# Per-batch prologue of self-attention: V projection moved to four other PSUM banks and interleaved with the first six score tiles, their row maxima and exponentials

A Trainium2 kernel in raw Bass, reviewed for correctness before it was run.

## The reference

~~~python
import numpy as np
import jax
import jax.numpy as jnp
def _softmax(x, axis=-1):
    return jax.nn.softmax(x, axis=axis)
def _gelu(x):
    return jax.nn.gelu(x, approximate=True)
def _silu(x):
    return jax.nn.silu(x)
def _sigmoid(x):
    return jax.nn.sigmoid(x)
def _layernorm(x, axis=-1, eps=1e-05):
    m = jnp.mean(x, axis=axis, keepdims=True)
    v = jnp.var(x, axis=axis, keepdims=True)
    return (x - m) / jnp.sqrt(v + eps)
def _scatter_add(tgt, idx, src, axis=0):
    return tgt.at[idx].add(src)
def _segment_sum(src, seg, n):
    return jax.ops.segment_sum(src, seg, n)
kernel_name = 'mk_xattn_seq_d1_seqx_r4_9a088f'
def setup_inputs(seed: int=0):
    np.random.seed(seed)
    _w = jnp.asarray
    def _rec_inputs():
        import jax
        import jax.numpy as jnp
        _rk = jax.random.key(seed)
        x = 7.22e-05 + 1 * jax.random.normal(jax.random.fold_in(_rk, 1), (2, 1024, 256), jnp.float32)
        _lenS = 1024 - jax.random.randint(jax.random.fold_in(_rk, 7), (2,), 0, max(1, 1024 // 4) + 1, jnp.int32)
        _lenS2 = 64 - jax.random.randint(jax.random.fold_in(_rk, 8), (2,), 0, max(1, 64 // 4) + 1, jnp.int32)
        _ctx_768P = jax.random.normal(jax.random.fold_in(_rk, 11), (2, 16, 192), jnp.float32)
        _ctx_768c = jax.random.dirichlet(jax.random.fold_in(_rk, 511), 0.3 * jnp.ones((16,), jnp.float32), (2, 64))
        _ctx_768t = jnp.einsum('bsk,bkd->bsd', _ctx_768c, _ctx_768P)
        _ctx_768t = _ctx_768t * jax.lax.rsqrt(jnp.mean(jnp.square(_ctx_768t)) + 1e-12) * 0.953939
        ctx_768 = -0.00055796 + 0.999787 * (_ctx_768t + 0.3 * jax.random.normal(jax.random.fold_in(_rk, 611), (2, 64, 192), jnp.float32))
        return (x, ctx_768)
    x, ctx_768 = _rec_inputs()
    def _L0_xattn_setup():
        import jax, jax.numpy as jnp
        import numpy as np
        D_MODEL = 256
        D_COND = 192
        N_HEADS = 16
        D_HEAD = 64
        D_ATTN = N_HEADS * D_HEAD
        D_FF = 4 * D_MODEL
        def _layernorm(x, g, b, eps=1e-05):
            mu = jnp.mean(x, axis=-1, keepdims=True)
            var = jnp.var(x, axis=-1, keepdims=True)
            return (x - mu) * jax.lax.rsqrt(var + eps) * g + b
        def _attention(xq, xkv, wq, wk, wv, wo, bo):
            B, S, _ = xq.shape
            T = xkv.shape[1]
            q = (xq @ wq).reshape(B, S, N_HEADS, D_HEAD)
            k = (xkv @ wk).reshape(B, T, N_HEADS, D_HEAD)
            v = (xkv @ wv).reshape(B, T, N_HEADS, D_HEAD)
            scale = D_HEAD ** (-0.5)
            attn = jnp.einsum('bihd,bjhd->bhij', q, k) * scale
            attn = jax.nn.softmax(attn, axis=-1)
            out = jnp.einsum('bhij,bjhd->bihd', attn, v).reshape(B, S, D_ATTN)
            return out @ wo + bo
        key = jax.random.key(seed)
        ks = jax.random.split(key, 16)
        B, S, T = (8, 256, 64)
        n = jax.random.normal
        inp = {'x': n(ks[0], (B, S, D_MODEL), jnp.float32), 'cond_emb': n(ks[1], (B, T, D_COND), jnp.float32), 'ln1_g': jnp.ones((D_MODEL,), jnp.float32), 'ln1_b': jnp.zeros((D_MODEL,), jnp.float32), 'ln2_g': jnp.ones((D_MODEL,), jnp.float32), 'ln2_b': jnp.zeros((D_MODEL,), jnp.float32), 'ln3_g': jnp.ones((D_MODEL,), jnp.float32), 'ln3_b': jnp.zeros((D_MODEL,), jnp.float32), 'sa_wq': n(ks[2], (D_MODEL, D_ATTN), jnp.float32) * D_MODEL ** (-0.5), 'sa_wk': n(ks[3], (D_MODEL, D_ATTN), jnp.float32) * D_MODEL ** (-0.5), 'sa_wv': n(ks[4], (D_MODEL, D_ATTN), jnp.float32) * D_MODEL ** (-0.5), 'sa_wo': n(ks[5], (D_ATTN, D_MODEL), jnp.float32) * D_ATTN ** (-0.5), 'sa_bo': jnp.zeros((D_MODEL,), jnp.float32), 'ca_wq': n(ks[6], (D_MODEL, D_ATTN), jnp.float32) * D_MODEL ** (-0.5), 'ca_wk': n(ks[7], (D_COND, D_ATTN), jnp.float32) * D_COND ** (-0.5), 'ca_wv': n(ks[8], (D_COND, D_ATTN), jnp.float32) * D_COND ** (-0.5), 'ca_wo': n(ks[9], (D_ATTN, D_MODEL), jnp.float32) * D_ATTN ** (-0.5), 'ca_bo': jnp.zeros((D_MODEL,), jnp.float32), 'ff_w1': n(ks[10], (D_MODEL, 2 * D_FF), jnp.float32) * D_MODEL ** (-0.5), 'ff_b1': jnp.zeros((2 * D_FF,), jnp.float32), 'ff_w2': n(ks[11], (D_FF, D_MODEL), jnp.float32) * D_FF ** (-0.5), 'ff_b2': jnp.zeros((D_MODEL,), jnp.float32)}
        return inp
    _L0_xattn_all = _L0_xattn_setup()
    _L0_xattn_in = {k: v for k, v in _L0_xattn_all.items() if k in ('ln1_g', 'ln1_b', 'ln2_g', 'ln2_b', 'ln3_g', 'ln3_b', 'sa_wq', 'sa_wk', 'sa_wv', 'sa_wo', 'sa_bo', 'ca_wq', 'ca_wk', 'ca_wv', 'ca_wo', 'ca_bo', 'ff_w1', 'ff_b1', 'ff_w2', 'ff_b2')}
    del _L0_xattn_all
    return {'x': x, 'ctx_768': ctx_768, 'L0_xattn_ln1_g': _L0_xattn_in['ln1_g'], 'L0_xattn_ln1_b': _L0_xattn_in['ln1_b'], 'L0_xattn_ln2_g': _L0_xattn_in['ln2_g'], 'L0_xattn_ln2_b': _L0_xattn_in['ln2_b'], 'L0_xattn_ln3_g': _L0_xattn_in['ln3_g'], 'L0_xattn_ln3_b': _L0_xattn_in['ln3_b'], 'L0_xattn_sa_wq': _L0_xattn_in['sa_wq'], 'L0_xattn_sa_wk': _L0_xattn_in['sa_wk'], 'L0_xattn_sa_wv': _L0_xattn_in['sa_wv'], 'L0_xattn_sa_wo': _L0_xattn_in['sa_wo'], 'L0_xattn_sa_bo': _L0_xattn_in['sa_bo'], 'L0_xattn_ca_wq': _L0_xattn_in['ca_wq'], 'L0_xattn_ca_wk': _L0_xattn_in['ca_wk'], 'L0_xattn_ca_wv': _L0_xattn_in['ca_wv'], 'L0_xattn_ca_wo': _L0_xattn_in['ca_wo'], 'L0_xattn_ca_bo': _L0_xattn_in['ca_bo'], 'L0_xattn_ff_w1': _L0_xattn_in['ff_w1'], 'L0_xattn_ff_b1': _L0_xattn_in['ff_b1'], 'L0_xattn_ff_w2': _L0_xattn_in['ff_w2'], 'L0_xattn_ff_b2': _L0_xattn_in['ff_b2']}
def reference(x, ctx_768, L0_xattn_ln1_g, L0_xattn_ln1_b, L0_xattn_ln2_g, L0_xattn_ln2_b, L0_xattn_ln3_g, L0_xattn_ln3_b, L0_xattn_sa_wq, L0_xattn_sa_wk, L0_xattn_sa_wv, L0_xattn_sa_wo, L0_xattn_sa_bo, L0_xattn_ca_wq, L0_xattn_ca_wk, L0_xattn_ca_wv, L0_xattn_ca_wo, L0_xattn_ca_bo, L0_xattn_ff_w1, L0_xattn_ff_b1, L0_xattn_ff_w2, L0_xattn_ff_b2):
    import jax
    import jax.numpy as jnp
    def _L0_xattn_ref(x, cond_emb, ln1_g, ln1_b, ln2_g, ln2_b, ln3_g, ln3_b, sa_wq, sa_wk, sa_wv, sa_wo, sa_bo, ca_wq, ca_wk, ca_wv, ca_wo, ca_bo, ff_w1, ff_b1, ff_w2, ff_b2):
        import jax, jax.numpy as jnp
        import numpy as np
        D_MODEL = 256
        D_COND = 192
        N_HEADS = 16
        D_HEAD = 64
        D_ATTN = N_HEADS * D_HEAD
        D_FF = 4 * D_MODEL
        def _layernorm(x, g, b, eps=1e-05):
            mu = jnp.mean(x, axis=-1, keepdims=True)
            var = jnp.var(x, axis=-1, keepdims=True)
            return (x - mu) * jax.lax.rsqrt(var + eps) * g + b
        def _attention(xq, xkv, wq, wk, wv, wo, bo):
            B, S, _ = xq.shape
            T = xkv.shape[1]
            q = (xq @ wq).reshape(B, S, N_HEADS, D_HEAD)
            k = (xkv @ wk).reshape(B, T, N_HEADS, D_HEAD)
            v = (xkv @ wv).reshape(B, T, N_HEADS, D_HEAD)
            scale = D_HEAD ** (-0.5)
            attn = jnp.einsum('bihd,bjhd->bhij', q, k) * scale
            attn = jax.nn.softmax(attn, axis=-1)
            out = jnp.einsum('bhij,bjhd->bihd', attn, v).reshape(B, S, D_ATTN)
            return out @ wo + bo
        h = _layernorm(x, ln1_g, ln1_b)
        x = _attention(h, h, sa_wq, sa_wk, sa_wv, sa_wo, sa_bo) + x
        h = _layernorm(x, ln2_g, ln2_b)
        x = _attention(h, cond_emb, ca_wq, ca_wk, ca_wv, ca_wo, ca_bo) + x
        h = _layernorm(x, ln3_g, ln3_b)
        p = h @ ff_w1 + ff_b1
        a, gate = (p[..., :D_FF], p[..., D_FF:])
        h = a * jax.nn.gelu(gate, approximate=False) @ ff_w2 + ff_b2
        return h + x
    x = _L0_xattn_ref(x, ctx_768, L0_xattn_ln1_g, L0_xattn_ln1_b, L0_xattn_ln2_g, L0_xattn_ln2_b, L0_xattn_ln3_g, L0_xattn_ln3_b, L0_xattn_sa_wq, L0_xattn_sa_wk, L0_xattn_sa_wv, L0_xattn_sa_wo, L0_xattn_sa_bo, L0_xattn_ca_wq, L0_xattn_ca_wk, L0_xattn_ca_wv, L0_xattn_ca_wo, L0_xattn_ca_bo, L0_xattn_ff_w1, L0_xattn_ff_b1, L0_xattn_ff_w2, L0_xattn_ff_b2)
    return x
_drawn_inputs = setup_inputs
def setup_inputs(seed=0):
    import zlib
    import numpy as np
    out = dict(_drawn_inputs(seed))
    spreads = {'L0_xattn_ln1_g': (1.0, 0.2),
     'L0_xattn_ln1_b': (0.0, 0.1),
     'L0_xattn_ln2_g': (1.0, 0.2),
     'L0_xattn_ln2_b': (0.0, 0.338),
     'L0_xattn_ln3_g': (1.0, 0.2),
     'L0_xattn_ln3_b': (0.0, 0.1),
     'L0_xattn_sa_bo': (0.0, 0.1),
     'L0_xattn_ca_bo': (0.0, 0.1),
     'L0_xattn_ff_b1': (0.0, 0.1),
     'L0_xattn_ff_b2': (0.0, 0.1)}
    factors = {}
    for name, (base, spread) in spreads.items():
        noise = np.random.default_rng([zlib.crc32(name.encode()), seed]).standard_normal(out[name].shape)
        drawn = base * np.exp(spread * noise) if base else spread * noise
        out[name] = jnp.asarray(drawn.astype(out[name].dtype))
    for name, factor in factors.items():
        out[name] = (out[name] * factor).astype(out[name].dtype)
    return out
~~~

## The kernel before

This version passed the check below.

Parts that the change does not touch are left out, as marked.

~~~python
from contextlib import ExitStack
import concourse.bass as bass
from concourse import mybir
F32 = mybir.dt.float32
F32R = mybir.dt.float32r
ALU = mybir.AluOpType
ACT = mybir.ActivationFunctionType
AX = mybir.AxisListType.X
ds = bass.ds
P = 128
BANK = 512
EPS = 1e-5
def build_block(nc, x, cond, ln1_g, ln1_b, ln2_g, ln2_b, ln3_g, ln3_b, sa_wq, sa_wk, sa_wv, sa_wo, sa_bo,
                ca_wq, ca_wk, ca_wv, ca_wo, ca_bo, ff_w1, ff_b1, ff_w2, ff_b2, out):
    B, S, D = x.shape
    T, DC = cond.shape[1:]
    DA = sa_wq.shape[1]
    FF = ff_w2.shape[0]
    DH = 64
    NH = DA // DH
    NP = NH // 2
    NT = S // P
    KD = D // P
    NF = FF // P
    UP = 4
    NU = NP * UP
    UT = 4
    NPT = 4
    SCALE = float(DH) ** -0.5
    assert (B, S, D, T, DC, DA, FF) == (2, 1024, 256, 64, 192, 1024, 1024)
    with ExitStack() as ctx:
        def sb(name, shape, dt=F32):
            return ctx.enter_context(nc.sbuf_tensor(name, shape, dt))
        def sem(name):
            return ctx.enter_context(nc.semaphore(name))
        X = sb("X", [P, NT, D])
        hT = [sb("hT_hi", [P, KD, S], F32R), sb("hT_lo", [P, KD, S], F32R)]
        PR = sb("PR", [P, 2, UT, S])
        PT = [sb("PT_hi", [P, NPT, BANK], F32R), sb("PT_lo", [P, NPT, BANK], F32R)]
        QKT = sb("QKT", [P, 4, S], F32R)
        QKS = sb("QKS", [P, 6, S], F32R)
        VS = [sb(f"VS{h}", [P, NT, P], F32R) for h in range(2)]
        VX = sb("VX", [P, NT, P], F32R)
        WV_hi = sb("WV_hi", [P, KD, DA], F32R)
        OT = [sb("OT_hi", [P, BANK], F32R), sb("OT_lo", [P, BANK], F32R)]
# ... lines 46 to 62 left out
        nmax = sb("nmax", [P, 4])
        den = sb("den", [P, 2, UT])
        rden = sb("rden", [P, 2, UT])
        cmax = sb("cmax", [P, 2, NH])
        csum = sb("csum", [P, 2, NH])
        crec = sb("crec", [P, 2, NH])
        M_d = nc.dram_tensor("scratch_m", [2, B, P, KD, DA], F32, kind="Internal").ap()
        VW_d = nc.dram_tensor("scratch_vw", [2, B, P, NP, D], F32, kind="Internal").ap()
        V_d = nc.dram_tensor("scratch_v", [NH, P, NT, P], F32, kind="Internal").ap()
        SC = [ctx.enter_context(nc.psum_tensor(f"SC{i}", [P, 2 * BANK], F32)) for i in range(2)]
        TP = [ctx.enter_context(nc.psum_tensor(f"TP{i}", [P, BANK], F32)) for i in range(2)]
        PV = ctx.enter_context(nc.psum_tensor("PV", [P, BANK], F32))
        MISC = ctx.enter_context(nc.psum_tensor("MISC", [P, BANK], F32))
        prf = PR[:, :, :, :].rearrange("p a b n -> p (a b) n")
        z = PR[:, 0, 0:2, :].rearrange("p a n -> p (a n)").rearrange("p (t d) -> p t d", d=D)
        h32 = PR[:, 0, 2:4, :]
        wk_a, wk_b, wv_a, wv_b = prf[:, 0, :], prf[0:DC - P, 1, :], prf[:, 2, :], prf[0:DC - P, 3, :]
        kblk = prf[:, 4:6, :].rearrange("p a n -> p (a n)").rearrange("p (n b c) -> p n b c", n=NP, b=B)
        vblk = prf[:, 6:8, :].rearrange("p a n -> p (a n)").rearrange("p (n b c) -> p n b c", n=NP, b=B)
        caq = prf[:, 0:2, :]
        wqT = prf[:, 2:4, :].rearrange("p a n -> p (a n)").rearrange("p (n c) -> p n c", c=D)
        E = [PR[:, 1, i, :] for i in range(4)]
        G = [PR[:, 1, 2, i * BANK:(i + 1) * BANK] for i in range(2)]
        U32 = [PR[:, 1, 3, i * BANK:(i + 1) * BANK] for i in range(2)]
        XN = PR[:, 1, 0:2, :].rearrange("p a n -> p (a n)").rearrange("p (t d) -> p t d", d=D)
        HB = [[SC[0][:, 0:BANK], SC[0][:, BANK:2 * BANK]], [PV[:, :], MISC[:, :]]]
        WV = [WV_hi, QKS[:, 4:6, :]]
        vstage = [VS[0][:, :, :], VS[1][:, :, :], VX[:, :, :], QKS[:, 3, :].rearrange("p (k c) -> p k c", c=P)]
        NV = 2 * NT
        Mx = [QKT[:, 0:2, :], QKT[:, 2:4, :]]
        vwf = QKS[:, 0:4, :].rearrange("p a n -> p (a n)").rearrange("p (l n d) -> p l n d", l=2, d=D)
        VWx = [vwf[:, 0], vwf[:, 1]]
        m_x = sem("m_x"); x_free = sem("x_free"); m_out = sem("m_out"); m_cst = sem("m_cst"); m_cnd = sem("m_cnd")
        m_kv = sem("m_kv"); m_caq = sem("m_caq"); m_cao = sem("m_cao"); m_scr = [sem(f"m_scr{i}") for i in range(4)]
        m_w = sem("m_w"); m_wo = [sem("m_wo0"), sem("m_wo1")]; m_f = [sem("m_f0"), sem("m_f1")]
        m_qk = [sem("m_qk0"), sem("m_qk1")]; m_q1 = [sem("m_q10"), sem("m_q11")]; m_v = [sem("m_v0"), sem("m_v1")]
        m_m = sem("m_m"); m_vw = sem("m_vw")
        waited = sem("waited")
        p_id = sem("p_id"); p_blk = sem("p_blk")
        p_w = sem("p_w"); p_wo = [sem("p_wo0"), sem("p_wo1")]; p_f = sem("p_f"); p_wh = sem("p_wh")
        p_xb = sem("p_xb"); p_cn = sem("p_cn")
        s_pre = sem("s_pre"); d_pre = sem("d_pre"); a_pre = sem("a_pre")
        d_st = sem("d_st"); d_mv = sem("d_mv"); a_sd = sem("a_sd"); d_rs = sem("d_rs"); d_z = sem("d_z")
        s_tr = sem("s_tr"); d_h = sem("d_h"); a_hh = sem("a_hh"); d_hl = sem("d_hl")
        s_sc = sem("s_sc"); d_max = sem("d_max"); a_exp = sem("a_exp"); d_rd = sem("d_rd")
        s_pt = sem("s_pt"); a_ph = sem("a_ph"); d_pl = sem("d_pl"); s_pv = sem("s_pv")
        a_oh = sem("a_oh"); d_ol = sem("d_ol"); s_op = sem("s_op"); d_x = sem("d_x")
        s_qkv = sem("s_qkv"); a_qkv = sem("a_qkv"); d_qkv = sem("d_qkv")
        p_wv = sem("p_wv"); s_v = sem("s_v"); a_v = sem("a_v"); d_v = sem("d_v"); m_vst = [sem(f"m_vst{i}") for i in range(4)]
        s_cs = sem("s_cs"); d_cm = sem("d_cm"); d_cs = sem("d_cs"); a_ce = sem("a_ce")
        d_csum = sem("d_csum"); d_cr = sem("d_cr"); s_ct = sem("s_ct"); a_ch = sem("a_ch"); d_cl = sem("d_cl")
        s_co = sem("s_co"); d_cx = sem("d_cx")
        s_ff = sem("s_ff"); a_g = sem("a_g"); d_u = sem("d_u"); a_uh = sem("a_uh"); d_ul = sem("d_ul")
        s_w2 = sem("s_w2"); d_fx = sem("d_fx")
        TERMS = [(0, 0), (0, 1), (1, 0)]
        PROJ = [("q", 0), ("k", 0), ("k", 1), ("q", 1)]
        NQ = len(PROJ)
        CHUNKS = 16
# ... lines 121 to 125 left out
        def _(sp):
# ... lines 127 to 140 left out
            def place_k(h):
                r = slice(64 * h, 64 * h + 64)
                move(QKS[0:64, 3 * h + 1:3 * h + 3, :], QKT[r, 2:4, :], m_qk[h])
                move(QKS[64:128, 3 * h + 1:3 * h + 3, :], QKT[r, 2:4, :], m_qk[h])
            def load_v(h, p):
# ... lines 146 to 180 left out
            with sp.Fori(0, B) as b:
                def moves(p, first, last):
# ... lines 183 to 193 left out
                    if last:
                        return
                    wait_apart(sp, d_qkv, NQ * (g + 1) + 3)
                    wait_apart(sp, s_sc, UT * (U0 + 2))
                    place_k(0)
                    place_q(0, 0, m_qk[0])
                    wait_apart(sp, d_qkv, NQ * (g + 1) + 4)
                    place_q(0, 1, m_q1[0])
                    wait_apart(sp, s_sc, UT * (U0 + 4))
                    place_k(1)
                    place_q(1, 0, m_qk[1])
# ... lines 205 to 210 left out
                def load_wo_next(h, p):
                    nxt = p + 1
                    load_wo(h, nxt % NP if isinstance(nxt, int) else nxt)
                wait_apart(sp, d_qkv, NQ * (b * NP) + NQ)
                place_k(0)
                place_q(0, 0, m_qk[0])
# ... lines 217 to 236 left out
                for h in range(2):
                    wait_apart(sp, m_qk[h], 64 * (b + 1) * NP)
                    wait_apart(sp, m_q1[h], 32 * (b + 1) * NP)
                for l in range(2):
                    move(Mx[l], M_d[l, ds(b, 1)].rearrange("a p k n -> p (a k) n"), m_m)
                wait_apart(sp, s_sc, UT * NU * (b + 1))
                for l in range(2):
                    move(VWx[l], VW_d[l, ds(b, 1)].rearrange("a p n d -> p (a n) d"), m_vw)
# ... lines 245 to 254 left out
        def _(pool):
# ... lines 256 to 294 left out
            with pool.Fori(0, B) as b:
                def add_bias(i, r):
# ... lines 297 to 301 left out
                    nc.gpsimd.tensor_tensor(X[:, rows, :], (XN if i == 0 else X)[:, rows, :],
                                            bias_row[:, i:i + 1, :].to_broadcast([P, 4, D]), ALU.add).then_inc(p_xb, 1)
                def split_wo(h, p, count):
                    g = b * NP + p
# ... lines 306 to 311 left out
                def split_w(p, count):
                    g = b * NP + p
                    pool.wait_ge(m_w, 32 * (g + 1))
                    wait_apart(pool, s_qkv, NQ * g)
                    split(w_raw[:, :, :, :], w_s[0][:, :, :, :], w_s[1][:, :, :, :], count).then_inc(p_w, 1)
                per_b = 3 * NP + 4
# ... lines 318 to 329 left out
                pool.wait_ge(m_w, 32 * ((b + 1) * NP + 1))
                wait_apart(pool, s_qkv, NQ * (b + 1) * NP)
                split(w_raw[:, :, :, :], w_s[0][:, :, :, :], w_s[1][:, :, :, :], base + 3 * NP).then_inc(p_w, 1)
                add_bias(1, 0)
                for t in range(NT):
                    C = b * NT + t
# ... lines 336 to 350 left out
        def _(pe):
# ... lines 352 to 354 left out
            nc.tensor.transpose(MISC[:, 0:P], cnd[:, 0:P], ident[:, :])
            nc.tensor.transpose(MISC[0:DC - P, P:2 * P], cnd[:, P:DC], ident[:, :]).then_inc(s_pre, 1)
            pe.wait_ge(d_pre, 1)
            pe.wait_ge(m_kv, 64)
# ... lines 359 to 374 left out
            for i in range(16):
# ... lines 376 to 380 left out
                for a in range(2):
                    o = bank[:, 256 * a:256 * a + 256]
                    if i < 8:
                        k, n = i // 4, 2 * (i % 4) + a
                        last = mm(o, wqT[:, n, k * P:(k + 1) * P], kblk[:, n, :, :], start=True, stop=True)
                    else:
                        last = mm(o, vblk[:, i - 8, a, :], X[:, i - 8, :], start=True, stop=True)
                last.then_inc(s_pre, 1)
# ... lines 389 to 395 left out
            with pe.Fori(0, B) as b:
                def project(n, bank):
                    kind, half = PROJ[n]
                    m = "qk".index(kind)
                    for c, (l, r) in enumerate(TERMS):
                        for k in range(KD):
                            last = mm(bank[:, :], w_s[l][:, m, k, :], hT[r][:, k, half * BANK:(half + 1) * BANK],
                                      start=(c == 0 and k == 0), stop=(c == 2 and k == KD - 1))
                    last.then_inc(s_qkv, 1)
                def scores(tau):
                    h, qt = tau // 8 % 2, tau % 8
                    for half in range(2):
                        for l in range(2):
                            last = mm(SC[tau % 2][:, half * BANK:(half + 1) * BANK], QKS[:, 3 * h, qt * P:(qt + 1) * P],
                                      QKS[:, 3 * h + 1 + l, half * BANK:(half + 1) * BANK], start=(l == 0), stop=(l == 1))
                    last.then_inc(s_sc, 1)
                def attend(U, s, j):
                    h = s // 2
                    pe.wait_ge(d_pl, NT * U + j + 1)
                    for l in range(2):
                        last = mm(PV[:, :], VS[h][:, j, :], PT[l][:, j % NPT, :], start=(j == 0 and l == 0),
                                  stop=(j == NT - 1 and l == 1))
                    last.then_inc(s_pv, 1)
                def project_out(U, h, k):
                    for i in (2 * k, 2 * k + 1):
                        for c, (l, r) in enumerate(TERMS):
                            last = mm(MISC[:, D * (i % 2):D * (i % 2) + D], OT[l][:, i * P:(i + 1) * P],
                                      wo_s[h][r][:, :], start=(c == 0), stop=(c == 2))
                    last.then_inc(s_op, 1)
                for r in range(2):
                    transpose_h(3 * b, r)
                pe.wait_ge(d_hl, 4 * (3 * b) + 4)
                pe.wait_ge(p_w, b * NP + 1)
                for n in range(NQ):
                    project(n, (MISC, PV, TP[0], TP[1])[n])
                pe.wait_ge(p_f, 4 + b * CHUNKS)
                for i in range(NV):
                    bank = (SC[0][:, 0:BANK], SC[0][:, BANK:2 * BANK], SC[1][:, 0:BANK], SC[1][:, BANK:2 * BANK])[i % 4]
                    if i >= 4:
                        pe.wait_ge(d_v, b * NV + i - 3)
                    for c, (l, r) in enumerate(TERMS):
                        for k in range(KD):
                            last = mm(bank, hT[l][:, k, i // 2 * P:(i // 2 + 1) * P], WV[r][:, k, i % 2 * BANK:(i % 2 + 1) * BANK],
                                      start=(c == 0 and k == 0), stop=(c == 2 and k == KD - 1))
                    last.then_inc(s_v, 1)
                pe.wait_ge(d_v, NV * (b + 1))
                pe.wait_ge(m_qk[0], 64 * (b * NP + 1))
                for tau in range(6):
                    if tau == 4:
                        pe.wait_ge(m_q1[0], 32 * (b * NP + 1))
                    if tau >= 2:
                        pe.wait_ge(a_exp, UT * NU * b + tau - 1)
                    scores(tau)
                def pair(p, first, last):
                    g, U0 = b * NP + p, b * NU + p * UP
                    for s in range(UP):
                        U = U0 + s
                        for jj in range(NT // 2):
                            if jj == 0:
                                pe.wait_ge(a_exp, UT * U + UT)
                            for j in (2 * jj, 2 * jj + 1):
                                if not (first and s == 0 and j < 2):
                                    pe.wait_ge(d_pl, NT * U + j - 1)
                                for i in range(UT):
                                    tr = nc.tensor.transpose(TP[j % 2][:, i * P:(i + 1) * P],
                                                             PR[:, s % 2, i, j * P:(j + 1) * P], ident[:, :])
                                tr.then_inc(s_pt, 1)
                            if jj == 0 and not (first and s == 0):
                                attend(U - 1, (s - 1) % UP, NT - 2)
                                attend(U - 1, (s - 1) % UP, NT - 1)
                            if jj == 1:
                                if s % 2 == 0:
                                    pe.wait_ge(m_v[s // 2], 16 * (g + 1))
                                if not (first and s == 0):
                                    pe.wait_ge(d_ol, U)
                            if jj >= 1:
                                attend(U, s, 2 * jj - 2)
                                attend(U, s, 2 * jj - 1)
                            tau = UT * s + 6 + jj
                            if not (last and tau >= 16):
                                pe.wait_ge(a_exp, UT * U0 + tau - 1)
                                if tau in (8, 16):
                                    pe.wait_ge(m_qk[tau // 8 % 2], 64 * (g + tau // 8))
                                if tau in (12, 20) or first and tau == 6:
                                    pe.wait_ge(m_q1[tau // 8 % 2], 32 * (g + max(tau // 8, 1)))
                                scores(tau)
                            if jj in (0, 3) and s < 2 and not last:
                                n = 2 * s + jj // 3
# ... lines 484 to 487 left out
                                elif n > 0:
                                    pe.wait_ge(d_qkv, NQ * (g + 1) + n)
                                project(n, MISC)
                            if jj in (1, 2) and not (first and s == 0):
                                if jj == 1:
                                    if s % 2 == 1:
                                        pe.wait_ge(p_wo[s // 2], g + 1)
                                    if s < 3 and not last:
                                        pe.wait_ge(d_qkv, NQ * (g + 1) + (1, 3, 4)[s])
                                    else:
                                        pe.wait_ge(d_x, 2 * U - 2)
                                else:
                                    pe.wait_ge(d_x, 2 * U - 1)
                                project_out(U - 1, (s - 1) % UP // 2, jj - 1)
# ... lines 502 to 505 left out
                UE = (b + 1) * NU
# ... lines 507 to 515 left out
                for t in range(NT + 3):
                    C = b * NT + t
# ... lines 518 to 521 left out
                    if t in (0, NT // 2):
                        pe.wait_ge(d_hl, 4 * L2 + (2 if t == 0 else 4))
                    if t == NT + 2:
                        transpose_h(L3, 0)
# ... lines 526 to 566 left out
                for r in range(2):
                    pe.wait_ge(d_hl, 4 * L3 + 2 * r + 2)
                    for f in range(NF + 2):
                        F = b * 2 * NF + r * NF + f
                        if r == 0 and f == 2:
                            transpose_h(L3, 1)
                        if f < NF:
                            if r or f >= 2:
                                pe.wait_ge(d_u, F - 1)
                            for part, col in enumerate((FF + f * P, f * P)):
                                for c, (l, m) in enumerate(TERMS):
                                    for k in range(KD):
                                        last = mm(SC[f % 2][:, part * BANK:(part + 1) * BANK], W1[l][:, k, col:col + P],
                                                  hT[m][:, k, r * BANK:(r + 1) * BANK],
                                                  start=(c == 0 and k == 0), stop=(c == 2 and k == KD - 1))
# ... lines 582 to 585 left out
        def _(act):
            for i in range(16):
                bank = SC[i // 2 % 2][:, BANK * (i % 2):BANK * (i % 2 + 1)]
                act.wait_ge(s_pre, 10 + i)
                if i >= NPT:
                    act.wait_ge(m_scr[i % NPT], 64 * (i // NPT))
                nc.scalar.copy(PT[0][:, i % NPT, :], bank).then_inc(a_pre, 1)
            for i in range(NPT):
                act.wait_ge(m_scr[i], 64 * (16 // NPT))
            with act.Fori(0, B) as b:
                def root(L, r):
                    act.wait_ge(d_mv, NT * L + 4 * r + 4)
                    nc.scalar.activation(sd[:, 4 * r:4 * r + 4], mv[:, 4 * r:4 * r + 4, 1], ACT.Sqrt, bias=EPS)\
                        .then_inc(a_sd, 1)
                def split_h(L, r):
                    for k in range(2):
                        act.wait_ge(d_h, 4 * L + 2 * r + k + 1)
                        nc.scalar.copy(hT[0][:, k, r * BANK:(r + 1) * BANK], h32[:, k, r * BANK:(r + 1) * BANK]).then_inc(a_hh, 1)
                def split_qkv(g, n, bank):
                    kind, half = PROJ[n]
                    act.wait_ge(s_qkv, NQ * g + n + 1)
                    nc.scalar.mul(QKT[:, 2 * "qk".index(kind), half * BANK:(half + 1) * BANK], bank[:, :],
                                  SCALE if kind == "q" else 1.0).then_inc(a_qkv, 1)
                def exp(U0, tau):
                    u = tau // UT
                    act.wait_ge(d_max, UT * U0 + tau + 1)
                    nc.scalar.activation(PR[:, u % 2, tau % UT, :], SC[tau % 2][:, :], ACT.Exp,
                                         bias=nmax[:, tau % 4:tau % 4 + 1],
                                         accum_out=den[:, u % 2, tau % UT:tau % UT + 1]).then_inc(a_exp, 1)
                def split_out(U, first):
                    act.wait_ge(s_pv, NT * U + NT)
                    if not first:
                        act.wait_ge(s_op, 2 * U)
                    nc.scalar.copy(OT[0][:, :], PV[:, :]).then_inc(a_oh, 1)
                for step in (root, split_h):
                    for r in range(2):
                        step(3 * b, r)
                for n in range(NQ):
                    split_qkv(b * NP, n, (MISC, PV, TP[0], TP[1])[n])
                for i in range(NV):
                    act.wait_ge(s_v, b * NV + i + 1)
                    if i >= 4:
                        act.wait_ge(m_vst[i % 4], 16 * (b * (NV // 4) + i // 4))
                    nc.scalar.copy(vstage[i % 4][:, :, 0:DH],
                                   SC[i % 4 // 2][:, BANK * (i % 2):BANK * (i % 2 + 1)].rearrange("p (h d) -> p h d", d=DH))\
                        .then_inc(a_v, 1)
                act.wait_ge(p_xb, 6 * b + 2)
                for tau in range(5):
                    exp(b * NU, tau)
                def pair(p, first, last):
                    g, U0 = b * NP + p, b * NU + p * UP
                    for s in range(UP):
                        U = U0 + s
                        for jj in range(NT // 2):
                            if not last and ((s < 2 and jj == 1) or (1 <= s < 3 and jj == 0)):
                                n = 2 * s - 1 + jj
                                if n == 0:
                                    for h in range(2):
                                        act.wait_ge(m_qk[h], 64 * (g + 1))
                                        act.wait_ge(m_q1[h], 32 * (g + 1))
                                split_qkv(g + 1, n, MISC)
                            for j in (2 * jj, 2 * jj + 1):
                                act.wait_ge(s_pt, NT * U + j + 1)
                                if not (first and s == 0 and j < NPT):
                                    act.wait_ge(s_pv, NT * U + j - NPT + 1)
                                nc.scalar.copy(PT[0][:, j % NPT, :], TP[j % 2][:, :]).then_inc(a_ph, 1)
                            if jj == 0 and not (first and s == 0):
                                split_out(U - 1, first and s == 1)
                            tau = UT * s + 5 + jj
                            if not (last and tau >= 16):
                                if jj == 3:
                                    act.wait_ge(d_rd, U + 1)
                                exp(U0, tau)
                pair(0, True, False)
                with act.Fori(1, NP - 1) as p:
                    pair(p, False, False)
                pair(NP - 1, False, True)
                L2, L3 = 3 * b + 1, 3 * b + 2
                root(L2, 0)
                split_out((b + 1) * NU - 1, False)
                split_h(L2, 0)
                root(L2, 1)
                for t in range(NT + 3):
                    C = b * NT + t
                    if t < NT:
                        act.wait_ge(d_cs, C + 1)
                        nc.scalar.activation(E[t % 4], E[t % 4], ACT.Exp).then_inc(a_ce, 1)
                    if t == 1:
# ... lines 674 to 678 left out
                    if 2 <= t < NT + 2:
                        for k in range(2):
                            act.wait_ge(s_ct, 2 * (C - 2) + k + 1)
                            if t >= 4:
                                act.wait_ge(s_co, C - 3)
                            nc.scalar.copy(PT[0][:, (2 * (t - 2) + k) % NPT, :], TP[k][:, :]).then_inc(a_ch, 1)
                root(L3, 1)
                for r in range(2):
                    for f in range(NF + 1):
                        F = b * 2 * NF + r * NF + f
                        if f < NF:
                            act.wait_ge(s_ff, F + 1)
                            if r or f >= 2:
                                act.wait_ge(d_u, F - 1)
                            nc.scalar.activation(G[f % 2], SC[f % 2][:, 0:BANK], ACT.Gelu,
                                                 bias=b1[:, NF + f:NF + f + 1]).then_inc(a_g, 1)
                        if f >= 1:
                            act.wait_ge(d_u, F)
                            if r or f - 1 >= NPT:
                                act.wait_ge(s_w2, F - NPT)
                            nc.scalar.copy(PT[0][:, (f - 1) % NPT, :], U32[(f - 1) % 2]).then_inc(a_uh, 1)
                        if r == 0 and f == 1:
                            split_h(L3, 1)
        @block.vector
        def _(dve):
            V = nc.vector
            sub = ALU.subtract
            dve.wait_ge(s_pre, 1)
            V.tensor_copy(cndT[:, 0, :], MISC[:, 0:P])
            V.tensor_copy(cndT[0:DC - P, 1, :], MISC[0:DC - P, P:2 * P]).then_inc(d_pre, 1)
            dve.wait_ge(p_blk, 2)
            for m, blk in enumerate((kblk, vblk)):
# ... lines 711 to 718 left out
            for i in range(4):
                dve.wait_ge(s_pre, 6 + i)
                V.tensor_copy(wqT[:, 2 * i:2 * i + 2, :].rearrange("p n c -> p (n c)"),
                              (TP[0], TP[1], PV, MISC)[i][:, :]).then_inc(d_pre, 1)
            for i in range(16):
                bank = SC[i // 2 % 2][:, BANK * (i % 2):BANK * (i % 2 + 1)]
                dve.wait_ge(a_pre, i + 1)
                V.tensor_tensor(PT[1][:, i % NPT, :], bank, PT[0][:, i % NPT, :].bitcast(F32), sub).then_inc(d_pre, 1)
            with dve.Fori(0, B) as b:
                def stats(L, tiles, src):
# ... lines 729 to 745 left out
                def split_h(L, r):
                    for k in range(2):
                        dve.wait_ge(a_hh, 4 * L + 2 * r + k + 1)
                        V.tensor_tensor(hT[1][:, k, r * BANK:(r + 1) * BANK], h32[:, k, r * BANK:(r + 1) * BANK],
                                        hT[0][:, k, r * BANK:(r + 1) * BANK].bitcast(F32), sub).then_inc(d_hl, 1)
                def split_qkv(g, n, bank):
                    kind, half = PROJ[n]
                    dve.wait_ge(a_qkv, NQ * g + n + 1)
                    m, cols = 2 * "qk".index(kind), slice(half * BANK, (half + 1) * BANK)
                    V.scalar_tensor_tensor(QKT[:, m + 1, cols], bank[:, :], SCALE if kind == "q" else 1.0,
                                           QKT[:, m, cols].bitcast(F32), ALU.mult, sub).then_inc(d_qkv, 1)
                def rowmax(U0, tau, fresh):
                    dve.wait_ge(s_sc, UT * U0 + tau + 1)
                    if not fresh:
                        dve.wait_ge(a_exp, UT * U0 + tau - 3)
                    V.tensor_reduce(nmax[:, tau % 4:tau % 4 + 1], SC[tau % 2][:, :], AX, ALU.max, negate=True).then_inc(d_max, 1)
                def split_out(U):
                    dve.wait_ge(a_oh, U + 1)
                    V.tensor_tensor(OT[1][:, :], PV[:, :], OT[0][:, :].bitcast(F32), sub).then_inc(d_ol, 1)
                def add_out(U, s, k):
                    dve.wait_ge(s_op, 2 * U + k + 1)
                    for i in (2 * k, 2 * k + 1):
                        t = UT * (s % 2) + i
                        last = V.scalar_tensor_tensor(X[:, t, :], MISC[:, D * (i % 2):D * (i % 2) + D],
                                                      rden[:, s % 2, i:i + 1], X[:, t, :], ALU.mult, ALU.add)
                    last.then_inc(d_x, 1)
                dve.wait_ge(m_x, 16 * (b + 1))
                dve.wait_ge(m_cst, 160)
                stats(3 * b, range(NT), XN)
                for r in range(2):
                    scale(3 * b, r, XN)
                for r in range(2):
                    gain(3 * b, r, 0)
                for r in range(2):
                    split_h(3 * b, r)
                for n in range(NQ):
                    split_qkv(b * NP, n, (MISC, PV, TP[0], TP[1])[n])
                for i in range(NV):
                    dve.wait_ge(a_v, b * NV + i + 1)
                    V.tensor_tensor(vstage[i % 4][:, :, DH:P],
                                    SC[i % 4 // 2][:, BANK * (i % 2):BANK * (i % 2 + 1)].rearrange("p (h d) -> p h d", d=DH),
                                    vstage[i % 4][:, :, 0:DH].bitcast(F32), sub).then_inc(d_v, 1)
                for tau in range(6):
                    rowmax(b * NU, tau, tau < 4)
                dve.wait_ge(p_xb, 6 * b + 2)
                def pair(p, first, last):
                    g, U0 = b * NP + p, b * NU + p * UP
                    for s in range(UP):
                        U = U0 + s
                        for jj in range(NT // 2):
                            if not last and ((s < 2 and jj == 1) or (1 <= s < 3 and jj == 0)):
                                split_qkv(g + 1, 2 * s - 1 + jj, MISC)
                            if jj >= 2 and not (first and s == 0):
                                add_out(U - 1, (s - 1) % UP, jj - 2)
                            for j in (2 * jj, 2 * jj + 1):
                                dve.wait_ge(a_ph, NT * U + j + 1)
                                V.tensor_tensor(PT[1][:, j % NPT, :], TP[j % 2][:, :], PT[0][:, j % NPT, :].bitcast(F32),
                                                sub).then_inc(d_pl, 1)
                            if jj == 0:
                                if not (first and s == 0):
                                    split_out(U - 1)
                                dve.wait_ge(a_exp, UT * U + UT)
                                if not (first and s < 2):
                                    dve.wait_ge(d_x, 2 * U - 2)
                                V.reciprocal(rden[:, s % 2, :], den[:, s % 2, :]).then_inc(d_rd, 1)
                            tau = UT * s + 6 + jj
                            if not (last and tau >= 16):
                                rowmax(U0, tau, False)
                            if last and s == 3 and jj == 3:
                                dve.wait_ge(d_x, 2 * U)
# ... lines 816 to 821 left out
                scale(L2, 0, X)
                split_out((b + 1) * NU - 1)
                gain(L2, 0, 1)
                add_out((b + 1) * NU - 1, 3, 0)
                split_h(L2, 0)
                add_out((b + 1) * NU - 1, 3, 1)
                dve.wait_ge(d_x, 2 * NU * (b + 1))
                stats(L2, range(NT // 2, NT), X)
                for t in range(NT + 3):
                    C = b * NT + t
                    if t < NT:
                        ps3 = SC[t % 2][:, :].rearrange("p (h k) -> p h k", k=T)
                        bc = lambda v: v[:, t % 2, :].rearrange("p (h a) -> p h a", a=1).to_broadcast([P, NH, T])
                        dve.wait_ge(s_cs, C + 1)
# ... lines 836 to 850 left out
                    if 2 <= t < NT + 2:
                        for k in range(2):
                            dve.wait_ge(a_ch, 2 * (C - 2) + k + 1)
                            slot = (2 * (t - 2) + k) % NPT
                            V.tensor_tensor(PT[1][:, slot, :], TP[k][:, :], PT[0][:, slot, :].bitcast(F32), sub).then_inc(d_cl, 1)
                    if t == 1:
                        gain(L2, 1, 1)
# ... lines 858 to 866 left out
                    if t >= 3:
                        if t in (3, 3 + NT // 2):
                            dve.wait_ge(p_xb, 6 * b + 3 + t // 5)
                        dve.wait_ge(s_co, C - 2)
                        V.tensor_tensor(X[:, t - 3, :], (PV, MISC)[(t - 3) % 2][:, 0:D], X[:, t - 3, :], ALU.add).then_inc(d_cx, 1)
                dve.wait_ge(d_cx, NT * (b + 1))
                stats(L3, range(NT // 2, NT), X)
                scale(L3, 1, X)
                for r in range(2):
                    for f in range(NF + 1):
                        F = b * 2 * NF + r * NF + f
# ... lines 878 to 887 left out
                        if r == 0 and f == 1:
                            gain(L3, 1, 2)
                            split_h(L3, 1)
                    dve.wait_ge(p_xb, 6 * b + 5 + r)
                    dve.wait_ge(s_w2, NF * (2 * b + r + 1))
                    for i in range(2):
                        xs = X[:, 4 * r + 2 * i:4 * r + 2 * i + 2, :].rearrange("p t d -> p (t d)")
                        V.tensor_tensor(xs, ((TP[0], TP[1]), (PV, MISC))[r][i][:, :], xs, ALU.add).then_inc(d_fx, 1)
_INS = ['x', 'ctx_768'] + ['L0_xattn_' + n for n in (
    'ln1_g', 'ln1_b', 'ln2_g', 'ln2_b', 'ln3_g', 'ln3_b', 'sa_wq', 'sa_wk', 'sa_wv', 'sa_wo', 'sa_bo',
    'ca_wq', 'ca_wk', 'ca_wv', 'ca_wo', 'ca_bo', 'ff_w1', 'ff_b1', 'ff_w2', 'ff_b2')]
_OUTS = [((2, 1024, 256), 'float32')]
def kernel(**inputs):
# ... lines 901 to 906 left out
    for name in _INS:
        a = _np.ascontiguousarray(inputs[name])
        arrays[f"in_{name}_dram"] = a
        args.append(nc.dram_tensor(f"in_{name}_dram", a.shape, _mybir.dt.from_np(a.dtype), kind="ExternalInput").ap())
    for i, (shape, dtype) in enumerate(_OUTS):
        dt = _mybir.dt.from_np(_np.dtype(dtype))
        args.append(nc.dram_tensor(f"out_{i}_dram", shape, dt, kind="ExternalOutput").ap())
# ... lines 914 to 918 left out
~~~

## The change

The V projection at the start of each batch no longer uses the score banks. It rotates over the banks that the QKV projection has just left (`VB = (MISC, PV, TP[0], TP[1])`), which frees `SC` for the first score tiles. TensorE issues scores 0 to 5 between V chunks 5 to 15, and VectorE and ScalarE interleave row maxima and exponentials in the same way. This overlaps the softmax start-up with the rest of the V projection. The wait for the residual copy of `XN` moves to the first exponential that overwrites `XN`.

~~~diff
--- before.py
+++ after.py
@@ -87,8 +87,9 @@
         XN = PR[:, 1, 0:2, :].rearrange("p a n -> p (a n)").rearrange("p (t d) -> p t d", d=D)
         HB = [[SC[0][:, 0:BANK], SC[0][:, BANK:2 * BANK]], [PV[:, :], MISC[:, :]]]
         WV = [WV_hi, QKS[:, 4:6, :]]
         vstage = [VS[0][:, :, :], VS[1][:, :, :], VX[:, :, :], QKS[:, 3, :].rearrange("p (k c) -> p k c", c=P)]
+        VB = (MISC, PV, TP[0], TP[1])
         NV = 2 * NT
         Mx = [QKT[:, 0:2, :], QKT[:, 2:4, :]]
         vwf = QKS[:, 0:4, :].rearrange("p a n -> p (a n)").rearrange("p (l n d) -> p l n d", l=2, d=D)
         VWx = [vwf[:, 0], vwf[:, 1]]
@@ -429,24 +430,28 @@
                 for n in range(NQ):
                     project(n, (MISC, PV, TP[0], TP[1])[n])
                 pe.wait_ge(p_f, 4 + b * CHUNKS)
                 for i in range(NV):
-                    bank = (SC[0][:, 0:BANK], SC[0][:, BANK:2 * BANK], SC[1][:, 0:BANK], SC[1][:, BANK:2 * BANK])[i % 4]
-                    if i >= 4:
+                    bank = VB[i % 4][:, :]
+                    if i < 4:
+                        pe.wait_ge(d_qkv, NQ * (b * NP) + i + 1)
+                    else:
                         pe.wait_ge(d_v, b * NV + i - 3)
                     for c, (l, r) in enumerate(TERMS):
                         for k in range(KD):
                             last = mm(bank, hT[l][:, k, i // 2 * P:(i // 2 + 1) * P], WV[r][:, k, i % 2 * BANK:(i % 2 + 1) * BANK],
                                       start=(c == 0 and k == 0), stop=(c == 2 and k == KD - 1))
                     last.then_inc(s_v, 1)
+                    if i >= 5 and i % 2 == 1:
+                        tau = (i - 5) // 2
+                        if tau == 0:
+                            pe.wait_ge(m_qk[0], 64 * (b * NP + 1))
+                        if tau == 4:
+                            pe.wait_ge(m_q1[0], 32 * (b * NP + 1))
+                        if tau >= 2:
+                            pe.wait_ge(a_exp, UT * NU * b + tau - 1)
+                        scores(tau)
                 pe.wait_ge(d_v, NV * (b + 1))
-                pe.wait_ge(m_qk[0], 64 * (b * NP + 1))
-                for tau in range(6):
-                    if tau == 4:
-                        pe.wait_ge(m_q1[0], 32 * (b * NP + 1))
-                    if tau >= 2:
-                        pe.wait_ge(a_exp, UT * NU * b + tau - 1)
-                    scores(tau)
                 def pair(p, first, last):
                     g, U0 = b * NP + p, b * NU + p * UP
                     for s in range(UP):
                         U = U0 + s
@@ -626,13 +631,13 @@
                     act.wait_ge(s_v, b * NV + i + 1)
                     if i >= 4:
                         act.wait_ge(m_vst[i % 4], 16 * (b * (NV // 4) + i // 4))
                     nc.scalar.copy(vstage[i % 4][:, :, 0:DH],
-                                   SC[i % 4 // 2][:, BANK * (i % 2):BANK * (i % 2 + 1)].rearrange("p (h d) -> p h d", d=DH))\
-                        .then_inc(a_v, 1)
-                act.wait_ge(p_xb, 6 * b + 2)
-                for tau in range(5):
-                    exp(b * NU, tau)
+                                   VB[i % 4][:, :].rearrange("p (h d) -> p h d", d=DH)).then_inc(a_v, 1)
+                    if i >= 6 and i % 2 == 0:
+                        if i == 14:
+                            act.wait_ge(p_xb, 6 * b + 2)
+                        exp(b * NU, (i - 6) // 2)
                 def pair(p, first, last):
                     g, U0 = b * NP + p, b * NU + p * UP
                     for s in range(UP):
                         U = U0 + s
@@ -782,12 +787,12 @@
                     split_qkv(b * NP, n, (MISC, PV, TP[0], TP[1])[n])
                 for i in range(NV):
                     dve.wait_ge(a_v, b * NV + i + 1)
                     V.tensor_tensor(vstage[i % 4][:, :, DH:P],
-                                    SC[i % 4 // 2][:, BANK * (i % 2):BANK * (i % 2 + 1)].rearrange("p (h d) -> p h d", d=DH),
+                                    VB[i % 4][:, :].rearrange("p (h d) -> p h d", d=DH),
                                     vstage[i % 4][:, :, 0:DH].bitcast(F32), sub).then_inc(d_v, 1)
-                for tau in range(6):
-                    rowmax(b * NU, tau, tau < 4)
+                    if i >= 5 and i % 2 == 1:
+                        rowmax(b * NU, (i - 5) // 2, i < 13)
                 dve.wait_ge(p_xb, 6 * b + 2)
                 def pair(p, first, last):
                     g, U0 = b * NP + p, b * NU + p * UP
                     for s in range(UP):
~~~

## The check

The check is the build for the chip, then a run in the instruction-level simulator with its race detector on. The run must end, and the outputs must be finite and agree with the reference within bounds. The ways it can end:

A. it passes
B. a data race: two accesses to the same memory (SBUF, PSUM or DRAM) that nothing orders, a PSUM bank conflict among them
C. a semaphore race: a wait that different increments can meet, or an increment or clear that is not ordered with a wait and can change what the wait sees
D. deadlock or hang: instructions wait on each other for ever, whether the build finds the cycle, the simulator stops, or the run times out
E. NaN or inf turns up in an output or on the way
F. wrong values: finite, but they differ from the reference by more than the check allows
G. a read of memory that was never written or still holds another tile's data, or an access out of bounds
H. the build refuses the kernel: no space, an operand or instruction that the hardware rules do not allow, or a check of the builder such as low-precision accumulation
I. the chip stops the program with an error

## The review, before the run

**New V banks.** V chunks 0 to 3 overwrite the banks of QKV items 0 to 3, in the same order.
- `pe.wait_ge(d_qkv, NQ * (b * NP) + i + 1)` waits for VectorE's split of item i. VectorE had itself waited on `a_qkv`, so both readers are finished.
- From chunk 4 on, `d_v >= b*NV + i - 3` means chunk i-4 has been split. VectorE's split follows `a_v`, so ScalarE has read that bank too.
- ScalarE and VectorE never read one V bank together, since VectorE waits `a_v` for the same chunk.

**Hand-over to the pairs.** `pe.wait_ge(d_v, NV * (b + 1))` still stands before `pair`. The unguarded first transposes into `TP`, the first `attend` into `PV` and the first projection into `MISC` therefore find their banks drained.

**Score banks.**
- `SC[0]` was last used by the LayerNorm transposes, which `d_hl` covers.
- `SC[1]` was last used by the previous batch's feed-forward, or by the set-up when b = 0. The old code wrote it earlier, at V chunk 2, with no further wait.
- Scores 2 to 5 wait `a_exp >= 128*b + tau - 1`, which is the exponential of tau-2. That exponential follows the row maximum on the same bank.

**Counts per batch.**
- Scores at i = 5, 7, …, 15 give tau 0 to 5. Row maxima use the same i. Exponentials at i = 6, 8, …, 14 give tau 0 to 4.
- These match the old ranges, and `pair` resumes at 6, 6 and 5.
- `i < 13` makes tau 0 to 3 fresh. Tau 4 and 5 wait for exponentials 0 and 1 before reusing `nmax`.

**Deadlock, with V, S, C, E, D, R for projection, scores, copy, exp, split, max.**
- PE: V0–V5 S0 V6 V7 S1 V8 V9 S2 … V14 V15 S5.
- ACT: C0–C6 E0 C7 C8 E1 … C14 E4 C15.
- DVE: D0–D5 R0 D6 D7 R1 … D14 D15 R5.
- S2 needs E0, which needs V6 and R0. R0 needs S0 and D5.
- S3 needs E1, from V8 and R1. S4 needs E2, from V10 and R2. S5 needs E3, from V12 and R3. Each is issued earlier.
- E4 needs R4, so S4 and D13, and `p_xb`. C15 and D15 come after it, and neither S4 nor R4 needs them.

**SBUF under the early exponentials.**
- Tau 0 to 3 write `PR[:, 0, 0:4]`, which held `z` and `h32`. PE's transposes and both `split_h` passes precede S0, and `s_sc` then `d_max` carries that to ScalarE.
- `XN` is `PR[:, 1, 0:2]`. Only tau 4 touches it so early, and `act.wait_ge(p_xb, 6 * b + 2)` at i = 14 stands before that exponential.

**`QKS` planes.** Scores of half 0 read planes 0 to 2. `vstage[3]` is plane 3 and the low part of WV is planes 4 and 5, so the interleaved work is disjoint. Half 1's placement overwrites planes 3 to 5. Its prologue wait is in left-out SP lines and should follow `d_v` or the stores.

**Shapes, accumulation, numerics.** Each `VB` entry is one [128, 512] fp32 bank, viewed as 8 heads by 64. Each group opens with `start` in a bank where no other group is open, which respects the Trainium skill's "PSUM — Partial Sum Buffer" rule on `first_mm`. The arithmetic and its terms are unchanged.

**Least trusted place.** Two new dependencies run into code not shown.
- S4 now waits `m_q1[0]` before V14. SP must issue `place_q(0, 1, …)` before its V-store loop waits for the last chunks. The SP wait shown is already for all NQ items, so the placement naturally follows `place_q(0, 0, …)`.
- E4 now waits `p_xb` before C15. Pool's first two bias adds must not depend, through SP, on the last V store. The first weight splits are prefetched: `load_wo` wraps with `nxt % NP`, and `m_w` runs one pair ahead. The adds need only `XN`, the bias and a free `X`.

A hidden wait that used `s_sc` as a sign that V was done would also weaken, but the shown SP waits start at tau 7, after the loop.

A 83%, B 5%, C 1%, D 7%, E 0.5%, F 2%, G 0.5%, H 0.5%, I 0.5%
Forecast: A

## The result

The version passed the check.

## Which parts matter

Each of these was run through the same check:

- the change without its part at lines 433 to 434 (from `bank = (SC[0][:, 0:BANK], SC[0][:, BANK:2 * BANK], SC[1][:, 0:BANK], S`) of the kernel before: failed with a data race ("PsumBankConflict: PSUM bank conflict (core 0): Activation READ(MISC) and the earlier DVE READ(MISC) both use PSUM bank 7, partitions 0-31, and nothing orders them: the earlier instruction is DVE instruction #65 and engine Activation is only synchronized with DVE instructions through #64. Two engines may not access one 2048-byte PSUM bank within the same 32-partition quadrant at the same time, reads included and whether or not their bytes overlap (here partitions 0-127 on DVE and 0-127 on Activation): the bank is one single-ported RAM per partition and th")
- the change without its part at lines 441 to 448 (from `pe.wait_ge(d_v, NV * (b + 1))`) of the kernel before: deadlocked ("DeadlockException: Deadlock detected! / simulate(): machine quiescent with 20 timeline(s) still parked — deadlock: /   core 0 I-1230: parked on DeviceAcquire { device: Engine { engine: PE, component: WAIT_STAGE }, role: OTHER, parts: DeviceParts { mask: 65535, mode: 0 } }")
- the change without its part at lines 630 to 634 (from `SC[i % 4 // 2][:, BANK * (i % 2):BANK * (i % 2 + 1)].rearrange("p (h d`) of the kernel before: failed with a data race ("PsumBankConflict: PSUM bank conflict (core 0): Activation READ(SC0) and the earlier PE WRITE(SC0) both use PSUM bank 0, partitions 0-31, and nothing orders them: the earlier instruction is PE instruction #160 and engine Activation is only synchronized with PE instructions through #152. Two engines may not access one 2048-byte PSUM bank within the same 32-partition quadrant at the same time, reads included and whether or not their bytes overlap (here partitions 0-127 on PE and 0-127 on Activation): the bank is one single-ported RAM per partition and the h")

## Why

**V banks.** The QKV projection leaves items 0 to 3 in `MISC`, `PV`, `TP[0]` and `TP[1]`. V chunks 0 to 3 follow in that order. `pe.wait_ge(d_qkv, NQ * (b * NP) + i + 1)` holds chunk i until VectorE has split item i.

The wait also serves ScalarE. ScalarE reads chunk i only after `s_v`, so PE's wait carries VectorE's finished read on to it.

The run without lines 433 to 434 put PE back in `SC` and dropped that wait. It failed on "Activation READ(MISC) and the earlier DVE READ(MISC)". The code suggests the QKV split against the copy of chunk 0, but the message does not name the source lines. New banks with only the wait missing were not run.

From chunk 4 on, `pe.wait_ge(d_v, b * NV + i - 3)` plays the same part. For i = 4 it asks for one split, which is chunk 0.

**Order on three engines.** In code order PE has scores 0 after V chunk 5. VectorE has row maximum 0 after split 5 and before split 6. ScalarE has exponential 0 after copy 6 and before copy 7. By count, all three had to move together.

- Without lines 441 to 448, PE keeps its scores after the V loop. VectorE stands at row maximum 0, waiting for `s_sc`, with six splits done. In PE's code, V chunk 10, which waits `d_v` for seven, comes before scores 0. So VectorE waits for PE's scores and PE waits for VectorE's seventh split. That run deadlocked, with an instruction parked on PE's wait stage. The count gives these two waits; the tool text does not name them.
- Without lines 630 to 634, ScalarE copies V from `SC`, which PE now fills with scores. The run failed on "Activation READ(SC0) and the earlier PE WRITE(SC0)". By count a deadlock also lay ahead. PE's scores 2 precede V chunk 10 and wait for exponential 0. ScalarE would run that only after copy 15, and its copy 10 waits for chunk 10. The race was reported first.

With all parts in, exponential 0 needs V chunk 6 and row maximum 0. Scores 2 come after V chunk 9, so everything they need from PE is already issued. Each later tile repeats this two chunks on.

**`SC` and `nmax`.** From tau 2 on, scores tau waits for `a_exp` of tau-2, and that exponential follows the row maximum on the same bank. The test `i < 13` makes tau 0 to 3 fresh. Tau 4 and 5 wait for exponentials 0 and 1, the last readers of their `nmax` columns. Making tau 4 fresh would remove the explicit wait for that reader (not run).

**`XN`.** Tau 4 writes `PR[:, 1, 0]`, part of `XN`. `act.wait_ge(p_xb, 6 * b + 2)` stands at i = 14, before that exponential. Within `PR`, tau 0 to 3 write only `PR[:, 0]`. Placing the wait one tile later could let the exponential overwrite what Pool reads (not run).

**Hand-over.** `pe.wait_ge(d_v, NV * (b + 1))` remains before `pair`, whose first two groups of transposes (j = 0 and 1) enter `TP` without a wait on `d_pl`. Its removal was not run.

**Not settled.** The waits on `m_qk[0]`, `m_q1[0]`, `m_vst` and `p_xb` inside the loop depend partly on SP and Pool lines left out above. The pass shows that they are met in both batches. It does not show by how much. VectorE's part was not left out in any run.

## On a chip

The pass says nothing about whether the overlap saves time on a chip, and no timing is shown. The Trainium skill's page "ScalarE: Activation LUTs" says that functions such as `exp` are spline approximations with an error budget. The margin against the check's bound on a chip remains open, since no chip run is shown.

## The review in hindsight

The forecast was right. The deciding step was writing the three issue orders side by side and finding that, among PE, ScalarE and VectorE, S2 to S5 each need only work issued earlier. The run with PE's scores left after the loop deadlocked, which shows that PE's order has to match the other two.

One argument was too narrow. "ScalarE and VectorE never read one V bank together, since VectorE waits `a_v` for the same chunk" covers only VectorE coming after ScalarE. The other direction, ScalarE's copy after VectorE's earlier read of that bank, is held by PE's `d_qkv` and `d_v` waits passed on through `s_v`. The first failed run reported exactly that kind of pair, two reads of `MISC`. The review described those waits as protection for PE's write and never named them as the order between the two readers.

The doubts on `m_q1[0]` and `p_xb` concerned lines left out above, and the pass closes them only for this program.

## What to carry to other kernels

When a PSUM bank gets a new user, check the new reader against the old reader as well as the writer against both. The Trainium skill's "PSUM — Partial Sum Buffer" counts two engines reading one bank and quadrant at the same time as a collision, and a run above failed on such a pair.

When work is interleaved into a loop on several in-order engines, write out each engine's sequence and follow each wait through the other engines: nothing it depends on may stand later in the waiting engine's own code. Moving only some engines gave a deadlock in one run and a bank conflict in another.
